# A change to a kernel

A Trainium2 kernel in raw Bass. Each change is traced through the code before it is run; then its result is given, and at the end why.

## The inputs

The reference program's inputs, by name, type and shape:

~~~text
L0_attn_x: float32 [1, 4096, 256]
L0_attn_W_q: float32 [256, 256]
L0_attn_W_dkv: float32 [256, 64]
L0_attn_W_uk: float32 [64, 256]
L0_attn_W_uv: float32 [64, 256]
L0_attn_W_o: float32 [256, 256]
L0_attn_ln_gamma: float32 [64]
L0_attn_ln_beta: float32 [64]
L0_ffn_w_gate: float32 [704, 256]
L0_ffn_w_up: float32 [704, 256]
L0_ffn_w_down: float32 [256, 704]
L1_attn_wq: float32 [256, 256]
L1_attn_wk: float32 [256, 256]
L1_attn_wv: float32 [256, 256]
L1_attn_wo_w: float32 [256, 256]
L1_attn_wo_b: float32 [256]
L1_ffn_cn_w1: float32 [256, 256]
L1_ffn_cn_b1: float32 [256]
L1_ffn_cn_w2: float32 [256, 128]
L1_ffn_cn_b2: float32 [128]
L1_ffn_cn_w3: float32 [128, 64]
L1_ffn_cn_b3: float32 [64]
L1_ffn_cn_w4: float32 [64, 1]
L1_ffn_cn_b4: float32 [1]
L1_ffn_gc_w1: float32 [256, 128]
L1_ffn_gc_b1: float32 [128]
L1_ffn_gc_w2: float32 [128, 64]
L1_ffn_gc_b2: float32 [64]
L1_ffn_gc_w3: float32 [64, 1]
L1_ffn_gc_b3: float32 [1]
L1_ffn_adaptive_range: float32 [1]
~~~

## The kernel

This version passes the check below. Parts that the changes do not touch are left out, as marked.

~~~python
from contextlib import ExitStack
import concourse.bass as bass
from concourse import mybir
F32 = mybir.dt.float32
BF16 = mybir.dt.bfloat16
U32 = mybir.dt.uint32
ALU = mybir.AluOpType
ACT = mybir.ActivationFunctionType
AX = mybir.AxisListType
T = 4096
D = 256
P = 128
DC = D // P
NT = T // P
HEADS = 16
HD = D // HEADS
LAT = 64
FF = 704
QB = 512
NQB = T // QB
QT = QB // P
GH = 4
PARTS = 3
SLOTS = ((0, 0), (1, 0), (0, 1), (1, 1), (2, 0), (0, 2))
SROWS = len(SLOTS) * HD
MROWS = SROWS + PARTS
VW = 32
EPS = 1e-5
MASKED = -1e30
ROUND = 1.5 * 2.0 ** 22
def pipeline(eng, n, stages, unroll=False):
    if unroll:
        for i in range(n + max(lag for lag, _ in stages)):
            for lag, step in stages:
                if 0 <= i - lag < n:
                    step(i - lag, (i - lag) % 2)
        return
    deepest = max(lag for lag, _ in stages)
    head = deepest + 2 + deepest % 2
    for i in range(head):
        for lag, step in stages:
            if i >= lag:
                step(i - lag, (i - lag) % 2)
    with eng.Fori(head // 2, n // 2) as r:
        for q in range(2):
            for lag, step in stages:
                step(r * 2 + (q - lag), (q - lag) % 2)
    for i in range(n, n + deepest):
        for lag, step in stages:
            if i - lag < n:
                step(i - lag, (i - lag) % 2)
def done(eng, sem, j, each=1, back=0):
    if isinstance(j, int) and j < back:
        return
    eng.wait_ge(sem, (j - back + 1) * each)
def landed(eng, sems, j, par, dmas=1):
    eng.wait_ge(sems[par], (j - par) * (8 * dmas) + 16 * dmas)
class Chain:
    def __init__(self, eng, sem, j, each):
        self.eng, self.sem, self.base, self.n, self.each = eng, sem, j * each, 0, each
    def link(self, ins):
        ins.then_inc(self.sem, 1)
        self.n += 1
        self.eng.wait_ge(self.sem, self.base + self.n)
    def end(self):
        assert self.n == self.each, (self.n, self.each)
class Core:
    def __init__(self, nc):
        self.nc, self.sems = nc, []
    def sem(self, name):
        self.sems.append(self.nc.alloc_semaphore(name=name))
        return self.sems[-1]
    def clear(self):
        self.nc.clear_and_free_semaphores(self.sems)
        self.nc.all_engine_barrier()
        self.sems = []
    def pair(self, name):
        return [self.sem(f"{name}_{i}") for i in range(2)]
def sbuf(nc, ctx, name, shape, dt=F32):
    return ctx.enter_context(nc.sbuf_tensor(name, shape, dt))
def tok(j, n):
    return bass.ds(j * n, n)
def project(nc, core, ps, ident, identb, layer, x_dram, x_all, w, tables, qT, kT, v_dram):
    G = 2
    N = NT // G
    L0 = layer == 0
# ... lines 87 to 99 stand in the diff
            w_uk = sb("wuk", [LAT, D])
            w_uv = sb("wuv", [LAT, D])
            gb = sb("gb", [LAT, 2])
            lat = sb("lat", [P, 2, G, LAT])
            latT = sb("latT", [LAT, 2, G * P])
            st = sb("st", [P, G, 6])
            mv = sb("mv", [P, G, 2])
            var = sb("var", [P, G])
            rstd = sb("rstd", [P, G])
            power = sb("power", [P, G])
        else:
# ... lines 111 to 124 stand in the diff
        prods = {n: core.sem(pre + n + "_prods") for n in "qk"}
        rotated = {n: core.sem(pre + n + "_rotated") for n in "qk"}
        casts = {n: core.sem(pre + n + "_casts") for n in "qk"}
        rests = {n: core.sem(pre + n + "_rests") for n in "qk"}
        turned = {n: core.sem(pre + n + "_turned") for n in "qk"}
        kept = {n: core.sem(pre + n + "_kept") for n in "qkv"}
        stored = {n: core.pair(pre + n + "_stored") for n in "qkv"}
        v_set = core.sem(pre + "v_set")
        if L0:
            lat_made = core.sem(pre + "lat_made")
            lat_steps = core.sem(pre + "lat_steps")
            lat_rstd = core.sem(pre + "lat_rstd")
            lat_normed = core.sem(pre + "lat_normed")
            latT_made = core.sem(pre + "latT_made")
            latT_kept = core.sem(pre + "latT_kept")
        xT_ps = ps[:, 0, :].rearrange("p (c t) -> p c t", c=DC)
        ps_of = {"q": ps[:, 1, :].rearrange("p (g d) -> p g d", g=G),
                 "k": ps[:, 2, :].rearrange("p (g d) -> p g d", g=G),
                 "v": ps[:, 3, :].rearrange("p (g d) -> p g d", g=G)}
        lat_ps = ps[:, 4, 0:G * LAT].rearrange("p (g d) -> p g d", g=G)
        latT_ps = ps[0:LAT, 7, 0:G * P]
# ... lines 146 to 152 stand in the diff
            def _(sp):
                n_w = 0
                loads = [(wq, w["wq"].rearrange("(c p) e -> p c e", p=P))]
                if L0:
                    loads += [(w_lat, w["w_dkv"].rearrange("(c p) e -> p c e", p=P)),
                              (w_uk, w["w_uk"]), (w_uv, w["w_uv"]),
                              (gb[:, 0:1], w["gamma"].rearrange("(p a) -> p a", a=1)),
                              (gb[:, 1:2], w["beta"].rearrange("(p a) -> p a", a=1))]
                else:
                    loads += [(wk, w["wk"].rearrange("(c p) e -> p c e", p=P)),
                              (wv, w["wv"].rearrange("(c p) e -> p c e", p=P))]
                for dst, src in loads:
                    sp.dma_start(dst if isinstance(dst, bass.AP) else dst[:], src).then_inc(w_in, 16)
                def load(j, par):
                    if L0:
                        done(sp, xT_made, j, back=2)
# ... lines 169 to 175 stand in the diff
                                 ).then_inc(t_got[ring], 16)
                def store(name):
                    def step(j, par):
                        done(sp, kept[name], j)
                        sp.dma_start(out[name][:, :, tok(j, G * P)], partT[:, slot[name]]
                                     ).then_inc(stored[name][0], 16)
                    return step
                def store_v(j, par):
# ... lines 184 to 199 stand in the diff
                    sp.wait_ge(stored["v"][par], 16 * (N // 2))
            @block.tensor
            def _(pe):
                pe.wait_ge(w_in, 16 * (6 if L0 else 3))
                def turn_x(j, par):
                    if L0:
                        landed(pe, x_got, j, par)
                    done(pe, xT_kept, j, back=1)
                    for g in range(G):
                        for c in range(DC):
                            src = x_in[:, par, g, c * P:(c + 1) * P] if L0 else x_all[:, G * j + g, c * P:(c + 1) * P]
                            mm = pe.transpose(xT_ps[:, c, g * P:(g + 1) * P], src, ident[:])
                    mm.then_inc(xT_made, 1)
                def product(name, weight, par, ps_out=None):
                    for g in range(G):
                        for c in range(DC):
                            mm = pe.matmul((ps_of[name] if ps_out is None else ps_out)[:, g, :],
                                           xT[:, par, c, g * P:(g + 1) * P], weight[:, c, :],
                                           start=(c == 0), stop=(c == DC - 1))
                    return mm
                def mul_x(j, par):
                    done(pe, xT_kept, j)
                    if L0:
                        done(pe, lat_normed, j, back=1)
                        product("", w_lat, par, lat_ps).then_inc(lat_made, 1)
                    done(pe, prods["q"], j, back=1)
                    product("q", wq, par).then_inc(made["q"], 1)
                    if not L0:
                        done(pe, prods["k"], j, back=1)
                        product("k", wk, par).then_inc(made["k"], 1)
                        done(pe, kept["v"], j, back=1)
                        product("v", wv, par).then_inc(made["v"], 1)
                def turn_lat(j, par):
                    done(pe, lat_normed, j)
                    done(pe, latT_kept, j, back=1)
                    for g in range(G):
                        mm = pe.transpose(latT_ps[:, g * P:(g + 1) * P], lat[:, par, g, :], ident[:])
                    mm.then_inc(latT_made, 1)
                def mul_lat(j, par):
                    done(pe, latT_kept, j)
                    for name, weight in (("k", w_uk), ("v", w_uv)):
                        done(pe, prods["k"] if name == "k" else kept["v"], j, back=1)
                        for g in range(G):
                            mm = pe.matmul(ps_of[name][:, g, :], latT[:, par, g * P:(g + 1) * P], weight[:],
                                           start=True, stop=True)
                        mm.then_inc(made[name], 1)
                def turn_parts(name):
                    def step(j, par):
# ... lines 248 to 256 stand in the diff
                                for g in range(G):
                                    mm = pe.transpose(pT_ps[name][:, 2 * a + c, g * P:(g + 1) * P],
# ... lines 259 to 268 stand in the diff
                def keep_x(j, par):
                    done(act, xT_made, j)
                    done(act, made["q"], j, back=2)
                    if not L0:
                        done(act, made["v"], j, back=2)
                    act.activation(xT[:, par], xT_ps, ACT.Copy).then_inc(xT_kept, 1)
                def keep_v(j, par):
                    if isinstance(j, int) and j == 0:
                        act.wait_ge(v_set, 1)
                    done(act, made["v"], j)
                    if not (isinstance(j, int) and j < 2):
                        landed(act, stored["v"], j - 2, par)
# ... lines 281 to 300 stand in the diff
                pool.wait_ge(v_set, 1)
                pool.memset(vpad[:, :, :, :, HD:HD + 1], 1.0).then_inc(v_set, 1)
                if L0:
                    pool.memset(power[:], -0.5).then_inc(v_set, 1)
                pool.wait_ge(v_set, 3 if L0 else 2)
# ... lines 306 to 322 stand in the diff
                    x = ps_of[name].rearrange("p g (h a d) -> p g h a d", h=nh, a=2)
                    pr = prod[:, slot[name]].rearrange("p m g (h d) -> p m g h d", h=nh)
                    full = [P, G, nh, half]
                    c = cs[:, ring].unsqueeze(2).to_broadcast(full)
                    s = sn[:, ring].unsqueeze(2).to_broadcast(full)
                    dve.tensor_tensor(pr[:, 0], x[:, :, :, 0, :], c, ALU.mult)
# ... lines 329 to 347 stand in the diff
                        steps.link(dve.bn_stats(st[:, g, :], lat_ps[:, g, :]))
# ... lines 349 to 354 stand in the diff
                        ins = dve.tensor_scalar(lat[:, par, g, :], lat_ps[:, g, :], mv[:, g, 0:1], rstd[:, g:g + 1],
                                                ALU.subtract, ALU.mult)
                    ins.then_inc(lat_normed, 1)
                def keep_lat(j, par):
                    done(dve, latT_made, j)
                    done(dve, made["v"], j, back=2)
                    dve.tensor_scalar(latT[:, par, :], latT_ps, gb[:, 0:1], gb[:, 1:2],
                                      ALU.mult, ALU.add).then_inc(latT_kept, 1)
                def keep_k(j, par):
                    done(dve, turned["k"], j)
                    if j >= 1:
# ... lines 366 to 387 stand in the diff
    SCALE = float(HD) ** -0.5
    def chunks(u):
        return queries(u) + 1 if causal else NT // 4
    def queries(u):
        return NQB - 1 - u % NQB
    def keys(u):
        return QT * chunks(u)
    def maxima(u):
        n = chunks(u)
        return [(h, qt, c, min(2, n - c)) for qt in range(QT) for h in range(GH) for c in range(0, n, 2)]
    def max_width(u, i):
        h, qt, c, n = maxima(u)[i]
        full = causal and c + n == chunks(u)
        return (n - 1) * QB + (qt + 1) * P if full else n * QB
    SEAM = 14
    EARLY = 6 if causal else 1
    ahead = [0 if causal and u % NQB >= NQB - EARLY else round(len(maxima((u + 2) % UNITS)) * SEAM / (keys(u) * GH))
             for u in range(UNITS)]
    hosted = [[((u + 1) % UNITS, i) for i in range(ahead[u - 1], len(maxima((u + 1) % UNITS)))
               if (u + 1) % NQB or not causal] +
              [((u + 2) % UNITS, i) for i in range(ahead[u])] for u in range(UNITS)]
    for first in (0, NQB) if causal else ():
        hosts = [(first - EARLY + e) % UNITS for e in range(EARLY)]
        spare = [max(1, keys(h) * QB * 4.6 - sum(max_width(*it) + 64 for it in hosted[h])) for h in hosts]
        items = list(range(len(maxima(first))))
        given = 0
        for e, h in enumerate(hosts):
            upto = len(items) if e == EARLY - 1 else round(len(items) * sum(spare[:e + 1]) / sum(spare))
            hosted[h] += [(first, i) for i in items[given:upto]]
            given = upto
    before_loop = [(0, i) for i in range(len(maxima(0)))] + [(1, i) for i in range(ahead[-1])]
    max_number, n_max = {}, len(before_loop)
    for u in range(UNITS):
        for item in hosted[u]:
            max_number[item] = n_max
            n_max += 1
    per_max = n_max - len(before_loop)
    assert per_max % 2 == 0
    def order(u):
        nk, nxt, todo = keys(u), (u + 1) % UNITS, hosted[u]
        slots = nk * GH
        last = max([n for n, (w, _) in enumerate(todo) if w == nxt], default=-1)
        near_end = slots - (SEAM if nk > QT else SEAM - 2)
        cost = [max_width(*item) + 64 for item in todo]
        total = sum(cost)
        need = sum(cost[:last + 1])
        at = []
        for n in range(len(todo)):
            upto = sum(cost[:n + 1])
            slot = upto / total * (slots - 1)
            if need / total * (slots - 1) > near_end:
                slot = upto / need * near_end if n <= last else \
                    near_end + (upto - need) / (total - need) * (slots - 1 - near_end)
            at.append(min(int(slot), slots - 1))
        gather_at = at[last]
        out, n = [], 0
        for kt in range(nk):
            for h in range(GH):
                out.append(("score", kt, h))
                slot = kt * GH + h
                for k, item in enumerate(todo):
                    if at[k] == slot:
                        out.append(("max", *item))
                        if k == last:
                            out.append(("gather",))
                if slot == gather_at + 5:
                    out.append(("turn_max",))
                if slot == 1 and u > 0:
                    out.append(("keep_out", u - 1))
            if kt >= 1:
                out.append(("values", kt - 1))
            if kt == 2 and u > 0:
                out.append(("turn_out", u - 1))
# ... lines 461 to 473 left out
    RING = ("score", "turn_max", "turn_out", "blank")
    place, n_ring, at_ring = [], [], 0
    for u in range(UNITS):
        n_ring.append(at_ring)
        if u == UNITS - 1:
            while (at_ring + sum(step[0] in RING for step in plan[u])) % 3:
                plan[u].append(("blank",))
        place.append([])
        for step in plan[u]:
            place[u].append(at_ring)
            at_ring += step[0] in RING
# ... lines 485 to 489 left out
    with ExitStack() as ctx:
        sb = lambda name, shape, dt=F32: sbuf(nc, ctx, pre + name, shape, dt)
# ... lines 492 to 507 left out
        ones_set = core.sem(pre + "ones_set")
        k_got = core.pair(pre + "k_got")
        v_got = core.pair(pre + "v_got")
        q_got = [core.sem(f"{pre}q_got_{i}") for i in range(4)]
        max_got = core.pair(pre + "max_got")
        scored = core.sem(pre + "scored")
        emptied = core.sem(pre + "emptied")
        values_done = core.sem(pre + "values_done")
        out_kept = core.sem(pre + "out_kept")
        out_recip = core.sem(pre + "out_recip")
        out_read = core.sem(pre + "out_read")
        max_scored = core.sem(pre + "max_scored")
        max_taken = core.sem(pre + "max_taken")
        neg_steps = core.sem(pre + "neg_steps")
        neg_set = core.sem(pre + "neg_set")
        ring = lambda at: ps[:, (0, 1, 7)[at % 3], :]
        flat = ps.rearrange("p b n -> p (b n)")
        NEG = PARTS * GH * QT
        with nc.Block() as block:
# ... lines 527 to 540 left out
            def _(sp):
                def load_group(gp, par):
                    for n, (kp, _) in enumerate(SLOTS):
                        src = kT[par * 64:par * 64 + 64, bass.ds(gp + 2 * kp, 1), :]
                        sp.dma_start(K[n * HD:(n + 1) * HD, par],
                                     src.rearrange("(h d) c t -> d h (c t)", d=HD)).then_inc(k_got[par], 16)
                    cols = bass.ds(gp * (2 * GH * VW) + par * GH * VW, GH * VW)
                    sp.dma_start(V[:, par], v_dram[:, cols].rearrange("(k p) n -> p k n", p=P)).then_inc(v_got[par], 16)
                def load_queries(gp, u):
                    par, qb = u // NQB, queries(u)
                    for n, (_, qp) in enumerate(SLOTS):
                        src = qT[par * 64:par * 64 + 64, bass.ds(gp + 2 * qp, 1), qb * QB:(qb + 1) * QB]
                        sp.dma_start(Q[n * HD:(n + 1) * HD, slot_of(u)],
                                     src.rearrange("(h d) c t -> d h (c t)", d=HD)).then_inc(q_got[slot_of(u)], 16)
# ... lines 555 to 584 left out
            def _(pe):
# ... lines 586 to 598 left out
                def turn_max(number, at):
                    pe.wait_ge(neg_steps, number * 5 + 5)
                    pe.transpose(ring(at).bitcast(BF16)[:, 0:P], negp_all[:], identb[:]).then_inc(scored, 1)
# ... lines 602 to 610 left out
                with pe.Fori(0, 2) as gp:
                    for u in range(UNITS):
# ... lines 613 to 618 left out
                        for step, at in zip(plan[u], place[u]):
                            what = step[0]
                            if what in RING:
                                pe.wait_ge(emptied, gp * per_ring + at + 1)
                            if what == "score":
# ... lines 624 to 626 left out
                                mm = pe.matmul(ring(at)[:, lo:QB], K[0:MROWS, u // NQB, h, kt * P:(kt + 1) * P],
                                               Q[0:MROWS, slot_of(u), h, lo:QB], start=True, stop=not diagonal)
                                if diagonal:
                                    mm = pe.matmul(ring(at)[:, lo:lo + P], identb[:], band[:, 1], start=False, stop=True)
# ... lines 631 to 655 left out
                            elif what == "turn_out":
                                pe.wait_ge(out_kept, gp * UNITS + step[1] + 2)
                                for t in range(QT):
                                    mm = pe.transpose(ring(at)[:, t * P:(t + 1) * P], outT[:, t * P:(t + 1) * P], ident[:])
                                mm.then_inc(scored, 1)
                            elif what == "blank":
                                pe.transpose(ring(at)[:, 0:P], ident[:], ident[:]).then_inc(scored, 1)
            @block.scalar
            def _(act):
                def keep_turned(par, at):
                    act.activation(negT[:, par, :], ring(at)[0:NEG].bitcast(BF16)[:, 0:P], ACT.Copy).then_inc(emptied, 1)
# ... lines 667 to 670 left out
                with act.Fori(0, 2) as gp:
                    for u in range(UNITS):
                        for step, at in zip(plan[u], place[u]):
# ... lines 674 to 678 left out
                            if what in RING:
                                act.wait_ge(scored, gp * per_ring + at + 2)
                            if what == "score":
                                _, kt, h = step
                                lo = width(u, kt)
                                act.activation(probs[:, (n_key[u] + kt) % 2, h, lo:QB], ring(at)[:, lo:QB], ACT.Exp,
# ... lines 685 to 687 left out
                            elif what == "turn_out":
                                act.activation(out[:].rearrange("p t h e -> p (t h e)"), ring(at), ACT.Copy).then_inc(emptied, 1)
                            elif what == "blank":
                                act.activation(blank[:, at % 2:at % 2 + 1], ring(at)[:, 0:1], ACT.Copy).then_inc(emptied, 1)
                            elif what == "keep_out":
                                v = step[1]
                                act.wait_ge(values_done, gp * per_key + n_key[v + 1] + 2)
                                act.activation(outT[:], ps[:, 6, :], ACT.Copy).then_inc(out_kept, 1)
            @block.vector
            def _(dve):
# ... lines 698 to 704 left out
                def gather(number, u, taken):
# ... lines 706 to 712 left out
                    steps.link(dve.tensor_tensor(left[:, 0, :], neg[:], negp[:, 0, :], ALU.subtract))
                    steps.link(dve.tensor_copy(negp[:, 1, :], left[:, 0, :]))
                    steps.link(dve.tensor_tensor(negp[:, 2, :], left[:, 0, :], negp[:, 1, :], ALU.subtract))
# ... lines 716 to 747 left out
def quantize(dve, steps, src, dst, n, bufs):
    amax, scale, inv, norm, step = bufs
    blocks = lambda ap: ap.rearrange("p (b e) -> p b e", e=16)
    p, nb = src.shape[0], n // 16
    wide = lambda ap: ap.unsqueeze(2).to_broadcast([p, nb, 16])
    steps.link(dve.tensor_reduce(amax, blocks(src), AX.X, ALU.max, apply_absolute_value=True))
# ... lines 754 to 756 left out
    steps.link(dve.tensor_tensor(blocks(norm), blocks(src), wide(inv), ALU.mult))
# ... lines 758 to 760 left out
    steps.link(dve.tensor_tensor(norm, norm, step, ALU.subtract))
    steps.link(dve.tensor_tensor(blocks(dst), blocks(norm), wide(scale), ALU.mult))
# ... lines 763 to 765 left out
def mlp_weights(nc, core, ps, ident, w, wguT, wdT):
    R = 88
    A = FF // R
    with ExitStack() as ctx:
        sb = lambda name, shape, dt=F32: sbuf(nc, ctx, "mw_" + name, shape, dt)
# ... lines 771 to 776 left out
        turned = core.sem("mw_turned")
        kept = core.sem("mw_kept")
        with nc.Block() as block:
# ... lines 780 to 805 left out
            def _(pe):
                for n, (need, _, items) in enumerate(turns):
                    pe.wait_ge(steps_done, need)
                    if n >= 2:
                        pe.wait_ge(kept, n - 1)
                    for m, (src, rows, cols) in enumerate(items):
                        mm = pe.transpose(ps[0:cols, n % 2, m * rows:(m + 1) * rows], src, ident[0:rows, 0:rows])
                    mm.then_inc(turned, 1)
            @block.scalar
            def _(act):
                for n, (_, dst, items) in enumerate(turns):
                    act.wait_ge(turned, n + 1)
                    act.activation(dst, ps[0:dst.shape[0], n % 2, 0:len(items) * items[0][1]], ACT.Copy).then_inc(kept, 1)
# ... lines 819 to 823 left out
def mlp(nc, core, ps, ident, x_dram, w_o, o_all, wguT, wdT):
    NK = -(-FF // P)
    with ExitStack() as ctx:
        sb = lambda name, shape, dt=F32: sbuf(nc, ctx, "mlp_" + name, shape, dt)
# ... lines 828 to 846 left out
        s = {n: core.sem("mlp_" + n) for n in names.split()}
# ... lines 848 to 855 left out
        with nc.Block() as block:
            @block.sync
            def _(sp):
                sp.dma_start(wo[:], w_o.rearrange("(c p) e -> p c e", p=P)).then_inc(s["w_in"], 16)
                def load(j, par):
                    done(sp, s["ln1_steps"], j, each=LN_STEPS, back=2)
                    sp.dma_start(x_in[:, par, :], x_dram[tok(j, P), :]).then_inc(x_got[par], 16)
                pipeline(sp, NT, [(0, load)], unroll=True)
            @block.tensor
            def _(pe):
# ... lines 866 to 879 left out
                def turn_x(j, par):
                    done(pe, s["x1_steps"], j, each=QUANT_STEPS)
# ... lines 882 to 896 left out
                def turn_h(j, par):
                    done(pe, s["h_steps"], j, each=QUANT_STEPS + 1)
                    done(pe, s["hq_kept"], j, each=2, back=1)
# ... lines 900 to 903 left out
                def go_down(j, par):
                    done(pe, s["hq_kept"], j, each=2)
# ... lines 906 to 911 left out
                pipeline(pe, NT, [(6, turn_h), (0, turn_o), (1, mix), (3, turn_x), (4, gate_up), (7, go_down)], unroll=True)
            @block.scalar
            def _(act):
                def keep_o(j, par):
                    done(act, s["o_turned"], j)
                    done(act, s["o_mixed"], j, back=2)
                    act.activation(oT[:, par], oT_ps, ACT.Copy).then_inc(s["o_kept"], 1)
                def keep_x(j, par):
                    done(act, s["xq_turned"], j)
                    done(act, s["gated"], j, back=2)
                    act.activation(xqT[:, par], xqT_ps, ACT.Copy).then_inc(s["xq_kept"], 1)
# ... lines 923 to 927 left out
                def keep_h(j, par):
# ... lines 929 to 931 left out
                    act.activation(hqT[:, par, 0:full], hqT_ps[:, 0:full], ACT.Copy).then_inc(s["hq_kept"], 1)
                    act.activation(hqT[0:FF - full * P, par, full], hqT_ps[0:FF - full * P, full], ACT.Copy
                                   ).then_inc(s["hq_kept"], 1)
                pipeline(act, NT, [(6, keep_h), (0, keep_o), (3, keep_x), (4, silu)])
            @block.gpsimd
            def _(pool):
                pool.memset(power[:], -0.5).then_inc(s["power_set"], 1)
                pool.wait_ge(s["power_set"], 1)
                def root(n):
                    def step(j, par):
                        done(pool, s[f"ln{n + 1}_steps"], j, each=LN_STEPS)
                        pool.tensor_tensor(rstd[n][:], var[n][:], power[:], ALU.pow).then_inc(s[f"root{n + 1}"], 1)
                    return step
                pipeline(pool, NT, [(8, root(1)), (2, root(0))])
            @block.vector
            def _(dve):
# ... lines 948 to 969 left out
                def norm(n):
                    def step(j, par):
                        done(dve, s[f"root{n + 1}"], j)
                        dve.tensor_scalar(o_all[:, tok(j, 1), :].rearrange("p a d -> p (a d)"), y[n][:], mv[n][:, 0:1],
                                          rstd[n][:, 0:1], ALU.subtract, ALU.mult).then_inc(s[f"x{n + 1}_made"], 1)
# ... lines 975 to 981 left out
                pipeline(dve, NT, [(8, stats2), (2, stats1), (5, hidden), (8, norm(1)), (2, norm(0)), (2, round_x)], unroll=True)
def mix_out(nc, core, ps, ident, x_all, o_all, w_o, b_o, xT_all, sums):
    with ExitStack() as ctx:
        sb = lambda name, shape, dt=F32: sbuf(nc, ctx, "mix_" + name, shape, dt)
# ... lines 986 to 991 left out
        names = "w_in o_turned o_kept o_mixed ln_steps root x_made x_turned x_kept x_summed biased power_set"
        s = {n: core.sem("mix_" + n) for n in names.split()}
# ... lines 994 to 996 left out
        with nc.Block() as block:
# ... lines 998 to 1002 left out
            def _(pe):
# ... lines 1004 to 1009 left out
                def mix(j, par):
                    done(pe, s["o_kept"], j)
                    done(pe, s["ln_steps"], j, each=LN_STEPS, back=1)
# ... lines 1013 to 1015 left out
                def turn_x(j, par):
# ... lines 1017 to 1022 left out
                pipeline(pe, NT, [(0, turn_o), (1, mix), (2, turn_x)], unroll=True)
            @block.scalar
            def _(act):
                def keep_o(j, par):
                    done(act, s["o_turned"], j)
                    done(act, s["o_mixed"], j, back=2)
                    act.activation(oT[:, par], oT_ps, ACT.Copy).then_inc(s["o_kept"], 1)
                def keep_x(j, par):
                    done(act, s["x_turned"], j)
                    act.activation(xT_all[:, :, tok(j, P)], xT_ps, ACT.Copy).then_inc(s["x_kept"], 1)
                pipeline(act, NT, [(0, keep_o), (2, keep_x)])
            @block.gpsimd
            def _(pool):
# ... lines 1036 to 1038 left out
                def add_bias(j, par):
                    done(pool, s["ln_steps"], j, each=LN_STEPS, back=2)
                    pool.tensor_tensor(xb[:, par, :], x_all[:, tok(j, 1), :].rearrange("p a d -> p (a d)"), bias[:],
                                       ALU.add).then_inc(s["biased"], 1)
                def root(j, par):
                    done(pool, s["ln_steps"], j, each=LN_STEPS)
                    pool.tensor_tensor(rstd[:], var[:], power[:], ALU.pow).then_inc(s["root"], 1)
                pipeline(pool, NT, [(0, add_bias), (1, root)])
            @block.vector
            def _(dve):
                def norm(j, par):
# ... lines 1050 to 1056 left out
                    done(dve, s["root"], j)
                    dve.tensor_scalar(x_all[:, tok(j, 1), :].rearrange("p a d -> p (a d)"), y[:], mv[:, 0:1],
                                      rstd[:, 0:1], ALU.subtract, ALU.mult).then_inc(s["x_made"], 1)
# ... lines 1060 to 1062 left out
                pipeline(dve, NT, [(1, norm), (2, sum_x)], unroll=True)
def coupling(nc, core, ps, w, xT_all, sums):
    CYCLES = 3
    N = T // QB
    H1, H2, H3 = D, D // 2, D // 4
    G1, G2 = D // 2, D // 4
    with ExitStack() as ctx:
        sb = lambda name, shape, dt=F32: sbuf(nc, ctx, "cn_" + name, shape, dt)
# ... lines 1071 to 1091 left out
        s = {n: core.sem("cn_" + n) for n in names.split()}
# ... lines 1093 to 1098 left out
        with nc.Block() as block:
            @block.sync
            def _(sp):
# ... lines 1102 to 1111 left out
                for dst, src in loads:
                    sp.dma_start(dst, src).then_inc(s["w_in"], 16)
# ... lines 1114 to 1121 left out
            def _(dve):
# ... lines 1123 to 1142 left out
                with dve.Fori(0, N // 2) as r:
                    for cyc in range(CYCLES):
                        for q in range(2):
# ... lines 1146 to 1157 left out
                            dve.tensor_tensor(b, b, turn[:, q, 1], ALU.subtract).then_inc(x_new[q], 1)
            @block.tensor
            def _(pe):
# ... lines 1161 to 1173 left out
                with pe.Fori(0, N // 2) as r:
# ... lines 1175 to 1200 left out
            def _(act):
# ... lines 1202 to 1212 left out
                with act.Fori(0, N // 2) as r:
# ... lines 1214 to 1232 left out
def finish(nc, core, ps, ident, x_all, xT_all, out):
    with ExitStack() as ctx:
        sb = lambda name, shape, dt=F32: sbuf(nc, ctx, "fin_" + name, shape, dt)
# ... lines 1236 to 1238 left out
        names = "turned ln_steps root normed power_set"
        s = {n: core.sem("fin_" + n) for n in names.split()}
        stored = core.pair("fin_stored")
        with nc.Block() as block:
            @block.tensor
            def _(pe):
                def turn(j, par):
                    done(pe, s["ln_steps"], j, each=LN_STEPS, back=2)
                    for c in range(DC):
                        mm = pe.transpose(ps[:, par, c * P:(c + 1) * P], xT_all[:, c, j * P:(j + 1) * P], ident[:])
                    mm.then_inc(s["turned"], 1)
                pipeline(pe, NT, [(0, turn)], unroll=True)
            @block.gpsimd
            def _(pool):
                pool.memset(power[:], -0.5).then_inc(s["power_set"], 1)
                pool.wait_ge(s["power_set"], 1)
                def root(j, par):
                    done(pool, s["ln_steps"], j, each=LN_STEPS)
                    done(pool, s["normed"], j, back=2)
                    pool.tensor_tensor(rstd[:, par:par + 1], var[:, par:par + 1], power[:], ALU.pow).then_inc(s["root"], 1)
                pipeline(pool, NT, [(0, root)])
            @block.vector
            def _(dve):
                def stats(j, par):
                    done(dve, s["turned"], j)
# ... lines 1264 to 1269 left out
                def norm(j, par):
                    done(dve, s["root"], j)
                    if not (isinstance(j, int) and j < 2):
                        landed(dve, stored, j - 2, par)
                    dve.tensor_scalar(z[:, par, :], y[:, par, :], mv[:, par, 0:1], rstd[:, par:par + 1],
                                      ALU.subtract, ALU.mult).then_inc(s["normed"], 1)
                pipeline(dve, NT, [(0, stats), (1, norm)], unroll=True)
            @block.sync
            def _(sp):
                def store(j, par):
                    done(sp, s["normed"], j)
                    sp.dma_start(out[tok(j, P), :], z[:, par, :]).then_inc(stored[par], 16)
                pipeline(sp, NT, [(0, store)], unroll=True)
                for par in range(2):
                    sp.wait_ge(stored[par], 16 * NT // 2)
def build(nc, t):
    core_ctx = ExitStack()
    with core_ctx as ctx:
        core = Core(nc)
        ps = ctx.enter_context(nc.psum_tensor("ps", [P, 8, 512], F32))
# ... lines 1290 to 1292 left out
        qT = nc.dram_tensor("qT_scratch", (P, DC * PARTS, T), BF16).ap()
        kT = nc.dram_tensor("kT_scratch", (P, DC * PARTS, T), BF16).ap()
# ... lines 1295 to 1343 left out
def kernel(**inputs):
# ... lines 1345 to 1355 left out
    half = HD // 2
    f0 = (f32(1.0) / f32(10000.0) ** (np.arange(half, dtype=f32) / f32(half))).astype(f32)
    f1 = np.exp(np.arange(0, D, 2, dtype=f32) * f32(-np.log(10000.0) / D)).astype(f32)
    for i, f in enumerate((f0, f1)):
        angle = (pos * f[None, :]).astype(f32)
        a[f"cos{i}"], a[f"sin{i}"] = np.cos(angle).astype(f32), np.sin(angle).astype(f32)
# ... lines 1362 to 1370 left out
~~~

## The check

Each version is built for the chip and then run in the instruction-level simulator with its race detector on. The run must end, and the outputs must be finite and agree with the reference within bounds. A version can fail by a data race, a semaphore race, a deadlock, NaN or inf, wrong values, a read of memory that it has not written, or a refusal by the build. The simulator fills memory that was never written with NaN and refuses most reads of bytes that still belong to an earlier tile.

## Change 1, to the kernel above

~~~diff
--- before.py
+++ after.py
@@ -87,13 +87,14 @@
     half = HD // 2 if L0 else D // 2
     nh = D // (2 * half)
     pre = f"proj{layer}_"
-    lag_k = 3 if L0 else 1
+    lag = {"q": 2, "k": 6 if L0 else 2}
+    RING = 8 if L0 else 4
     with ExitStack() as ctx:
         sb = lambda name, shape, dt=F32: sbuf(nc, ctx, pre + name, shape, dt)
         x_in = sb("x", [P, 2, G, D]) if L0 else None
         xT = sb("xT", [P, 2, DC, G * P])
-        cs = sb("cos", [P, 4, G, half])
-        sn = sb("sin", [P, 4, G, half])
+        cs = sb("cos", [P, RING, G, half])
+        sn = sb("sin", [P, RING, G, half])
         wq = sb("wq", [P, DC, D])
         if L0:
             w_lat = sb("wlat", [P, DC, LAT])
@@ -111,14 +112,14 @@
             wk = sb("wk", [P, DC, D])
             wv = sb("wv", [P, DC, D])
         prod = sb("prod", [P, 2, 4, G, D // 2])
-        rot = sb("rot", [P, 2, G, D])
+        rot = sb("rot", [P, 2, 2, G, D])
         rest = sb("rest", [P, 2, G, D])
         part = sb("part", [P, 2, PARTS, G, D], BF16)
         partT = sb("partT", [P, 2, 2 * PARTS, G * P], BF16)
         vpad = sb("vpad", [P, 2, G, HEADS, VW])
         w_in = core.sem(pre + "w_in")
         x_got = core.pair(pre + "x_got")
-        t_got = [core.sem(f"{pre}t_got_{i}") for i in range(4)]
+        t_got = [core.sem(f"{pre}t_got_{i}") for i in range(RING)]
         xT_made = core.sem(pre + "xT_made")
         xT_kept = core.sem(pre + "xT_kept")
         made = {n: core.sem(pre + n + "_made") for n in "qkv"}
@@ -146,7 +147,6 @@
         pT_all = ps[:, 5:7, :].rearrange("p b n -> p (b n)").bitcast(BF16)
         pT_ps = {n: pT_all[:, 0:DC * PARTS * G * P].rearrange("p (c t) -> p c t", c=DC * PARTS) for n in "qk"}
         slot = {"q": 0, "k": 1}
-        lag = {"q": 1, "k": lag_k}
         out = {"q": qT, "k": kT}
         with nc.Block() as block:
             @block.sync
@@ -169,7 +169,7 @@
                         sp.dma_start(x_in[:, par], x_dram[tok(j, G * P), :].rearrange("(g p) d -> p g d", p=P)
                                      ).then_inc(x_got[par], 16)
                 def load_tables(j, par, ring):
-                    done(sp, prods["k"], j, back=4)
+                    done(sp, prods["k"], j, back=RING)
                     sp.dma_start(cs[:, ring], tables[0][tok(j, G * P), :].rearrange("(g p) d -> p g d", p=P)
                                  ).then_inc(t_got[ring], 16)
                     sp.dma_start(sn[:, ring], tables[1][tok(j, G * P), :].rearrange("(g p) d -> p g d", p=P)
@@ -184,16 +184,16 @@
                     done(sp, kept["v"], j)
                     sp.dma_start(v_dram[tok(j, G * P), :].rearrange("(g p) n -> p g n", p=P),
                                  vpad[:, par].rearrange("p g h n -> p g (h n)")).then_inc(stored["v"][par], 16)
-                for i in range(N + lag_k + 1):
-                    if i < N:
-                        load(i, i % 2)
-                        load_tables(i, i % 2, i % 4)
-                    if 0 <= i - 2 < N:
-                        store("q")(i - 2, i % 2)
-                    if 0 <= i - lag_k < N:
-                        store_v(i - lag_k, (i - lag_k) % 2)
-                    if 0 <= i - lag_k - 1 < N:
-                        store("k")(i - lag_k - 1, (i - lag_k - 1) % 2)
+                for i in range(-1, N + lag["k"] + 2):
+                    if i + 1 < N:
+                        load(i + 1, (i + 1) % 2)
+                        load_tables(i + 1, (i + 1) % 2, (i + 1) % RING)
+                    if 0 <= i - lag["k"] - 2 < N:
+                        store("k")(i - lag["k"] - 2, i % 2)
+                    if 0 <= i - lag["k"] < N:
+                        store_v(i - lag["k"], (i - lag["k"]) % 2)
+                    if 0 <= i - lag["q"] - 2 < N:
+                        store("q")(i - lag["q"] - 2, i % 2)
                 for name in "qk":
                     sp.wait_ge(stored[name][0], 16 * N)
                 for par in range(2):
@@ -248,9 +248,10 @@
                         done(pe, rests[name], j, each=2)
                         done(pe, casts[name], j, each=2)
                         if name == "q":
-                            done(pe, kept["k"], j, back=lag_k)
+                            done(pe, kept["q"], j, back=1)
+                            done(pe, kept["k"], min(j + lag["q"] - lag["k"], N - 1))
                         else:
-                            done(pe, kept["q"], min(j + lag_k - 1, N - 1))
+                            done(pe, kept["q"], min(j + lag["k"] - lag["q"] - 1, N - 1))
                             done(pe, kept["k"], j, back=1)
                         for a in range(PARTS):
                             for c in range(DC):
@@ -259,10 +260,10 @@
                                                       part[:, slot[name], a, g, c * P:(c + 1) * P], identb[:])
                         mm.then_inc(turned[name], 1)
                     return step
-                stages = [(0, turn_x), (1, mul_x)]
+                stages = [(lag["k"] + 2, turn_parts("k")), (0, turn_x)]
                 if L0:
-                    stages += [(2, turn_lat), (3, mul_lat)]
-                stages += [(2, turn_parts("q")), (lag_k + 1, turn_parts("k"))]
+                    stages += [(3, turn_lat), (5, mul_lat)]
+                stages += [(lag["q"] + 2, turn_parts("q")), (1, mul_x)]
                 pipeline(pe, N, stages, unroll=True)
             @block.scalar
             def _(act):
@@ -281,20 +282,25 @@
                     act.activation(vpad[:, par, :, :, 0:HD],
                                    ps_of["v"].rearrange("p g (h d) -> p g h d", h=HEADS), ACT.Copy
                                    ).then_inc(kept["v"], 1)
-                def cast(name):
+                def cast(name, a):
                     def step(j, par):
-                        done(act, rotated[name], j)
-                        done(act, turned[name], j, back=1)
-                        act.activation(part[:, slot[name], 0], rot[:, slot[name]], ACT.Copy).then_inc(casts[name], 1)
-                        act.wait_ge(rests[name], j * 2 + 1)
-                        act.activation(part[:, slot[name], 1], rest[:, slot[name]], ACT.Copy).then_inc(casts[name], 1)
+                        if a == 0:
+                            done(act, rotated[name], j)
+                            done(act, turned[name], j, back=1)
+                            src = rot[:, slot[name], par]
+                        else:
+                            act.wait_ge(rests[name], j * 2 + 1)
+                            src = rest[:, slot[name]]
+                        act.activation(part[:, slot[name], a], src, ACT.Copy).then_inc(casts[name], 1)
                     return step
                 def keep_q(j, par):
                     done(act, turned["q"], j)
                     if not (isinstance(j, int) and j < 1):
                         act.wait_ge(stored["q"][0], j * 16)
                     act.activation(partT[:, 0], pT_ps["q"], ACT.Copy).then_inc(kept["q"], 1)
-                pipeline(act, N, [(0, keep_x), (2, keep_q), (1, cast("q")), (lag_k, cast("k")), (lag_k, keep_v)])
+                pipeline(act, N, [(0, keep_x), (lag["k"], keep_v), (lag["k"] + 1, cast("k", 0)),
+                                  (lag["q"] + 2, keep_q), (lag["q"] + 1, cast("q", 0)),
+                                  (lag["k"] + 1, cast("k", 1)), (lag["q"] + 1, cast("q", 1))])
             @block.gpsimd
             def _(pool):
                 pool.memset(vpad[:], 0.0).then_inc(v_set, 1)
@@ -306,17 +312,17 @@
                 def rotate(name):
                     def step(j, par):
                         done(pool, prods[name], j)
-                        done(pool, casts[name], j, each=2, back=1)
-                        done(pool, rests[name], j, each=2, back=1)
+                        done(pool, casts[name], j, each=2, back=2)
+                        done(pool, rests[name], j, each=2, back=2)
                         pr = prod[:, slot[name]].rearrange("p m g (h d) -> p m g h d", h=nh)
-                        ro = rot[:, slot[name]].rearrange("p g (h a d) -> p g h a d", h=nh, a=2)
+                        ro = rot[:, slot[name], par].rearrange("p g (h a d) -> p g h a d", h=nh, a=2)
                         pool.tensor_tensor(ro[:, :, :, 0, :], pr[:, 0], pr[:, 1], ALU.subtract)
                         pool.tensor_tensor(ro[:, :, :, 1, :], pr[:, 2], pr[:, 3], ALU.add).then_inc(rotated[name], 1)
                     return step
                 def root(j, par):
                     done(pool, lat_steps, j, each=2 * G + 1)
                     pool.tensor_tensor(rstd[:], var[:], power[:], ALU.pow).then_inc(lat_rstd, 1)
-                pipeline(pool, N, ([(1, root)] if L0 else []) + [(1, rotate("q")), (lag_k, rotate("k"))])
+                pipeline(pool, N, ([(2, root)] if L0 else []) + [(lag["q"], rotate("q")), (lag["k"], rotate("k"))])
             @block.vector
             def _(dve):
                 def products(name, par, ring):
@@ -329,19 +335,21 @@
                     dve.tensor_tensor(pr[:, 1], x[:, :, :, 1, :], s, ALU.mult)
                     dve.tensor_tensor(pr[:, 2], x[:, :, :, 0, :], s, ALU.mult)
                     return dve.tensor_tensor(pr[:, 3], x[:, :, :, 1, :], c, ALU.mult)
-                def angles(name, j, par, ring):
-                    done(dve, made[name], j)
-                    dve.wait_ge(t_got[ring], 32 * (j // 4 + 1))
-                    done(dve, rotated[name], j, back=1)
-                    products(name, par, ring).then_inc(prods[name], 1)
-                def split(name, j):
-                    dve.wait_ge(casts[name], j * 2 + 1)
-                    dve.tensor_tensor(rest[:, slot[name]], rot[:, slot[name]], part[:, slot[name], 0],
-                                      ALU.subtract).then_inc(rests[name], 1)
-                    dve.wait_ge(casts[name], j * 2 + 2)
-                    dve.tensor_tensor(part[:, slot[name], 2], rest[:, slot[name]], part[:, slot[name], 1],
-                                      ALU.subtract).then_inc(rests[name], 1)
-                def norm_lat(j, par):
+                def angles(name):
+                    def step(j, par):
+                        done(dve, made[name], j)
+                        dve.wait_ge(t_got[j % RING], 32 * (j // RING + 1))
+                        done(dve, rotated[name], j, back=1)
+                        products(name, par, j % RING).then_inc(prods[name], 1)
+                    return step
+                def leave(name, a):
+                    def step(j, par):
+                        dve.wait_ge(casts[name], j * 2 + a + 1)
+                        src = rot[:, slot[name], par] if a == 0 else rest[:, slot[name]]
+                        dst = rest[:, slot[name]] if a == 0 else part[:, slot[name], 2]
+                        dve.tensor_tensor(dst, src, part[:, slot[name], a], ALU.subtract).then_inc(rests[name], 1)
+                    return step
+                def stats_lat(j, par):
                     done(dve, lat_made, j)
                     steps = Chain(dve, lat_steps, j, 2 * G + 1)
                     for g in range(G):
@@ -349,6 +357,7 @@
                         steps.link(dve.bn_aggr(mv[:, g, :], st[:, g, :]))
                     steps.link(dve.tensor_scalar(var[:], mv[:, :, 1], EPS, None, ALU.add))
                     steps.end()
+                def norm_lat(j, par):
                     done(dve, lat_rstd, j)
                     done(dve, latT_made, j, back=2)
                     for g in range(G):
@@ -366,22 +375,13 @@
                         dve.wait_ge(stored["k"][0], j * 16)
                     dve.tensor_copy(partT[:, 1], pT_ps["k"]).then_inc(kept["k"], 1)
                 dve.wait_ge(w_in, 16 * (6 if L0 else 3))
-                for i in range(N + lag_k + 1):
-                    j = i - 1
-                    if 0 <= j < N:
-                        if L0:
-                            norm_lat(j, j % 2)
-                        angles("q", j, j % 2, j % 4)
-                    if L0 and 0 <= i - 2 < N:
-                        keep_lat(i - 2, i % 2)
-                    if 0 <= i - lag_k < N:
-                        angles("k", i - lag_k, (i - lag_k) % 2, (i - lag_k) % 4)
-                    if 0 <= j < N:
-                        split("q", j)
-                    if 0 <= i - lag_k < N:
-                        split("k", i - lag_k)
-                    if 0 <= i - lag_k - 1 < N:
-                        keep_k(i - lag_k - 1, (i - lag_k - 1) % 2)
+                stages = [(4, keep_lat)] if L0 else []
+                stages += [(lag["k"] + 2, keep_k)]
+                stages += [(2, stats_lat)] if L0 else []
+                stages += [(lag["q"], angles("q")), (lag["k"], angles("k")), (lag["k"] + 1, leave("k", 0))]
+                stages += [(2, norm_lat)] if L0 else []
+                stages += [(lag["q"] + 1, leave("q", 0)), (lag["k"] + 1, leave("k", 1)), (lag["q"] + 1, leave("q", 1))]
+                pipeline(dve, N, stages, unroll=True)
 def attention(nc, core, ps, ident, identb, layer, causal, qT, kT, v_dram, o_all):
     pre = f"att{layer}_"
     UNITS = 2 * NQB
~~~

### Trace

1. Hunks in order.
 - Header: `lag = {"q": 2, "k": 6 if L0 else 2}`, `RING` 8 or 4. `cs`/`sn` get RING slots.
 - Buffers: `rot` gains a parity dim, and `t_got` has RING semaphores.
 - The old `lag` dict goes.
 - `load_tables`: back becomes RING.
 - SP loop: starts at -1, with new store offsets.
 - `turn_parts`: new waits on `kept["q"]` and `kept["k"]` (PSUM banks 5 and 6).
 - PE stages are reordered.
 - ACT: `cast` is split in two, with new stages.
 - Pool: `rotate` uses `rot[..., par]` with back=2, and the lags move.
 - DVE: `angles`, `leave`, `stats_lat` and `norm_lat` become separate steps, run by an unrolled `pipeline`.

2. Names and space. Every printed use of `lag_k` is replaced; `ring` inside `products` comes from `j % RING`. N = 16. `rot` grows from 4096 to 8192 bytes per partition. In layer 0 `cs`+`sn` grow by 2·4·2·8·4 = 512 bytes; in layer 1 RING stays 4. Growth is small, so no sum is needed. placeholder

3. `pipeline` on ACT, layer 0. The deepest lag is 7, so head = 7+2+1 = 10 and `Fori(5, 8)` covers i = 10..15; the tail is 16..22. In the loop `keep_v` has j ≥ 4, so `landed(act, stored["v"], j - 2, par)` counts from a real store. Layer 1: deepest is 4 (`keep_q`), head 6, `Fori(3, 8)`. Pool layer 0: deepest 6, head 8; the first symbolic `rotate("k")` has j = 2, so back=2 waits for 2, which is correct. Parity is `(q-lag)%2`, a Python int, and r*2 is even, so it matches j%2.

4. Does the double-buffered `rot` get overwritten early? `rotate(j)` waits `done(pool, casts[name], j, each=2, back=2)`, value 2(j-1), and the same on `rests`. For j = 2 that is 2: cast 0, cast 1, leave 0 and leave 1 of j = 0 are complete, and those include both readers of `rot[..., 0]`. For j = 15 the value is 28, covering j = 13. Readers: `cast(name, 0)` waits `rotated`; `leave(name, 0)` waits `casts` 2j+1, which follows it.

5. `rest` and `part` are still single. `leave(j, 0)` writes `rest`; its last ACT reader is `cast(j-1, 1)`. The wait `casts >= 2j+1` counts that cast, because ACT issues each name as 0,1,0,1 and ACT is strict FIFO in the Trainium skill's PSUM page. The DVE reader `leave(j-1, 1)` is covered by the same wait: `turn_parts(j-1)` waited for its `rests` 2j, and `cast(j, 0)` waited for `turned` of j-1 before it raised `casts` to 2j+1. The same-engine read of `rest` in `leave(j, 1)` is protected by more than queue order: it waits `casts >= 2j+2`, and `cast(j, 1)` waited `rests >= 2j+1`, the completion of the write. `part[0]` is rewritten after `done(act, turned[name], j, back=1)`, and `part[1]` follows on ACT; `part[2]` is written after `casts` 2j+2, which also lies behind that wait.

6. Banks 5 and 6, shared by `pT_ps["q"]` and `pT_ps["k"]`: are transposes and evacuations alternated? Layer 0 PE order is turn_k(i-8) … turn_q(i-4).
 - At i = 4..7, turn_q 0..3 wait `kept["q"]` j-1; the `kept["k"]` argument is -4..-1, so `done` returns.
 - At i = 8, turn_k(0) waits `kept["q"]` of min(0+6-2-1, 15) = 3, the last q issued; turn_q(4) then waits `kept["k"]` of 0.
 - At i = 20, turn_k(12) waits q 15, and turn_k 13..15 wait `kept["k"]` j-1.
 - Layer 1: turn_k(j) waits q j-1, turn_q(j) waits k j.
 Every access pair is ordered, so DVE, ACT and PE never meet there.

7. Deadlock, layer 0, PE iteration i (middle i = 12).
 - turn_k(4) needs leave k1(4) and cast k1(4), both from iteration 11, plus keep_q(7), iteration 11, and keep_k(3), iteration 11.
 - turn_x(12) needs keep_x(11).
 - turn_lat(9) needs norm_lat(9), DVE 11, and keep_lat(8), first in DVE 12. That waits `latT_made` 8 and `made["v"]` 6, both PE 11.
 - mul_lat(7) needs angles k(6), DVE 12, and keep_v(6), ACT 12. Ahead of angles k on DVE are keep_k(4), which needs turn_k(4), issued earlier in PE 12, stats_lat(10) and angles q(10), which need mul_x(10) from PE 11. keep_v follows keep_x(12), which needs turn_x(12), also earlier.
 - turn_q(8) needs keep_k(4) in DVE 12, already free.
 - mul_x(11) needs norm_lat(10) and angles q(10). norm_lat sits after leave k0(5), which needs cast k0(5); that needs rotate k(5), Pool 11, and turn_k(4). The root for 10 is first on Pool 12.
 No edge points forward.

8. The ACT–DVE exchange at the end of an iteration: ACT runs k0, keep_q, q0, k1, q1; DVE runs k0, norm_lat, q0, k1, q1. Does keep_q(8) block a cast that DVE needs before PE can issue turn_q(8)? turn_q(8) needs only keep_k(4) and products of iteration 11, and norm_lat precedes leave q0, so keep_q is released. Cast k1 needs leave k0; leave k1 needs cast k1; cast q1 needs leave q0. These run in a line.

9. Pool 12: rotate q(10) needs angles q(10) and iteration-11 casts and rests of 8; rotate k(6) likewise. angles q(11) in DVE 13 needs rotate q(10), with no cycle.

10. Layer 1, i = 12: turn_k(8), turn_x(12), turn_q(8), mul_x(11). mul_x needs angles q and k(10) and keep_v(10), each fed by mul_x(10) in PE 11. DVE starts with keep_k(8), released by turn_k(8). The order holds.

11. SP. At i = -1 it loads 0; at i it loads i+1, waiting `xT_made` of i-1 and, in layer 0, `prods["k"]` of i-7 (DVE i-1). Stores k(i-8), v(i-6), q(i-4) wait on iteration i. keep_k, keep_q and keep_v need stores of at most i-1. The range ends at 23 in layer 0 (store k 15) and 19 in layer 1. All 16 stores go out, matching `16 * N`.

12. Tables. Slot j % 8 is refilled after `prods["k"]` of j-8; angles q of j-8 ran earlier on DVE. The wait is 32·(j//8+1): 32, then 64, so only both full DMAs meet it, and the next pair cannot start early. Layer 1 is the same with 4.

13. Split statistics. `lat_ps` (bank 4) is held until `lat_normed`, because mul_x(j+1) waits for it. `var` is rewritten by stats(j+1) after norm_lat(j) waited `lat_rstd`; `rstd` is rewritten after `lat_steps` of stats(j+1), queued behind norm_lat(j) on DVE. `lat` parity waits `latT_made` j-2, and `latT` parity waits `made["v"]` j-2.

14. Weighing. No fault was found. The riskiest new access is the shared bank pair 5–6 with a four-iteration skew between q and k, closed by `done(pe, kept["q"], min(j + lag["k"] - lag["q"] - 1, N - 1))` and its mirror for q. The next riskiest, `rot`, is closed by the back=2 waits. The forecast is a pass.

Verdict before the run: it passes the check (chance of passing: 91 in 100).

### Result

The version failed with a data race.

~~~text
RaceCondition: Single-core race (core 0)
READ(proj1_vpad) without proper synchronization with prior op WRITE(proj1_vpad) which is Pool instruction #165, but this READ is only synchronized with Pool instructions through #164. The current op is SDMA packets on HWDGE queue of SP (qSPDynamicHW) engines 0,1,2,3,4,5,6,7,8,9,10,11,12,13,14,15 (#487 on engine 0).
Prior Instruction I-27328 :  PL Memset wait:S[proj1_v_set]>=1 out=[dt.float32@proj1_vpad_set+16:[[2048, 128], [32, 64]]] mode=Const constant=1065353216  update:S[proj1_v_set]++1
Current Instruction I-26154 :  SP DMACopy wait:S[proj1_v_kept]>=1 out=[dt.float32@v_scratch_set:[[512, 128], [65536, 2], [1, 512]]] in=[dt.float32@proj1_vpad_set:[[2048, 128], [512, 2], [1, 512]]] queue=qSPDynamicHW mode=Copy oob_is_err=True cce_op=AluOpType.bypass single_packet=False ant_dge_precooked=True  update:S[proj1_v_stored_0]+=16
~~~

## Trying a fix

In layer 1, SP's first V store, released by `proj1_v_kept` >= 1, reads `proj1_vpad` with Pool ordered only through #164, while #165 is the memset that writes the ones column `HD:HD + 1`. `keep_v` of j = 0 waits `v_set` >= 1, which counts the zeroing memset alone. Before the change, layer 1's ACT ran `cast("q")` of 0 before `keep_v` of 0; its `rotated` wait came from Pool work behind both memsets and covered the gap. The new ACT stage list puts `keep_v` at lag 2 and the casts at lag 3, so that cover is gone; layer 0 keeps it with lags 6 and 3. The repair must make `keep_v` wait for every memset, which `kept["v"]` then passes on to SP without moving a stage.

~~~diff
--- before.py
+++ after.py
@@ -276,5 +276,5 @@
                 def keep_v(j, par):
                     if isinstance(j, int) and j == 0:
-                        act.wait_ge(v_set, 1)
+                        act.wait_ge(v_set, 3 if L0 else 2)
                     done(act, made["v"], j)
                     if not (isinstance(j, int) and j < 2):
~~~

The full count, 2 in layer 1 and 3 in layer 0, orders both `vpad` memsets before `keep_v` of 0 and so before every V store. It is the last value `v_set` reaches, so no later increment can race with the wait. Pool's memsets wait only on each other, so no cycle arises, and no space changes. The remaining risk is a second layer 1 fault hidden behind this one; its banks, `rot`, tables and waits recount cleanly. Chance of passing: 92 in 100.

The patched version passed the check.

The patched version passed, which confirms the cause, but it was not run on a chip. The patch cures the fault: in layer 1 the wait now counts both `vpad` memsets. The V stores need only the two `vpad` memsets, so "every memset" asks for more than the fault requires: the value 3 in layer 0 also counts the `power` memset. It adds no new order there, since `cast("q", 0)` of 0, which precedes `keep_v` of 0 on ACT, already stands behind that count. No stage moved, the change is kept whole, and the printed lines show no other place to mend.

## Why change 1 failed

The deciding rule is that engines order each other only through semaphores, as the Trainium skill's architecture page states: a store inherits only the Pool work that the waits behind it counted. The chip has the same hazard: a store overtaking the memset would write zeros in place of ones to `v_scratch`.

The trace in hindsight. No step visited `v_set`. Step 1 noted only "ACT: `cast` is split in two, with new stages", and step 3 examined `keep_v` only for j ≥ 4 and its `stored["v"]` wait. Step 10 closed layer 1 with "keep_v(10), each fed by mul_x(10)" at a middle trip; the first trip, where the special branch `j == 0` runs, was skipped. It was assumed that a stage could move within ACT's list if its own waits were unchanged.

The printed lines sufficed: the removed and the new stage lists stand side by side in the diff, and the threshold 1 can be set against the two `then_inc(v_set, 1)` on `vpad`. Following `kept["v"]` from `store_v(0)` back through `made["v"]` in layer 1 reaches no Pool instruction after the zeroing memset.

Step 14's "No fault was found" therefore overlooked one. Step 11 also states the `xT_made` wait without its `if L0:` guard; layer 1 has no such wait, and nothing in the result turns on it. The counts in steps 2 to 4, 6 and 12 hold on recount.

To carry over. When stages of one engine's pipeline are reordered or given new lags, list which cross-engine orders the earlier stages' waits supplied to the moved one, per layer and at the first trip. Compare each one-time wait's threshold with all the setup writes its consumers read.
